# A change to a kernel

A Trainium2 kernel in raw Bass. Each change is traced through the code before it is run; then its result is given, and at the end why.

## The kernel

This version passes the check below. Parts that the changes do not touch are left out, as marked.

~~~python
import math
import concourse.bass as bass
from concourse import mybir
from contextlib import ExitStack
P = 128
F32 = mybir.dt.float32
BF16 = mybir.dt.bfloat16
I32 = mybir.dt.int32
ALU = mybir.AluOpType
ACT = mybir.ActivationFunctionType
AX = mybir.AxisListType
def gnn_ffn_program(nc, x, src, dst, edge_type, rel_w, h_bias, loop_w, wr, br, w1, b1, w2, b2, out):
    N, D = x.shape
    E = src.shape[0]
    R = rel_w.shape[0]
    H = w1.shape[1]
    KC = D // P
    HC = H // P
    NB = -(-N // P)
    LAST = N - (NB - 1) * P
# ... lines 21 to 25 left out
    J = 3
    EP = 128
    GE = J * EP
    WHOLE_PAIR = J * P
    PAIRS_FULL = E // WHOLE_PAIR
    SLOTS = 8
    RING = 14
    QUAD = 4
    STAGES = 2
    TURNS = (2, 3)
    LAG = 2
    AHEAD = 7
# ... lines 38 to 41 left out
    RAW_BATCH = 4
    RAW_KEPT = 3 * RAW_BATCH
    NG_FULL = E // GE
    NG = -(-E // GE)
    NGT = -(-NG // 8) * 8
    LOAD = 8
    CONSTS = 7
    GT = 5
# ... lines 50 to 52 left out
    OPEN = P + W
    WAIT_CLEAR = 3
    LOOP, LOOP_TAKE, CLOSE, CLEAR, RELATION, ENTER, DEVIATE, NORM = -1, 0, 1, 2, 2, 4, 5, 6
    TURN, TURN_TAKE, UP, GELU, DOWN, LEAVE = 7, 8, 9, 10, 12, 13
    TICKS = NG + LAG + LEAVE
    def closing_group(b):
# ... lines 59 to 62 left out
        return min(NG - 1, math.ceil((share * E + spread) / GE) - 1)
# ... lines 64 to 69 left out
    def raw_tiles(k):
        first = J * RAW_BATCH * k % (J * RAW_KEPT)
        return slice(first, first + J * RAW_BATCH)
    SIDED = sum(sided(g) for g in range(NG))
    closes = [closing_group(b) for b in range(NB)]
# ... lines 75 to 82 stand in the diff
    BANK = 512
    assert NB == NCH * CH and NCH % 2 == 1 and NGT <= GT * P and W * R == P
    ctx = ExitStack()
    with ctx:
        def sb(name, shape, dt=F32):
            return ctx.enter_context(nc.sbuf_tensor(name, shape, dt))
        def sem(name):
            return ctx.enter_context(nc.semaphore(name))
# ... lines 91 to 93 left out
        residual_chunks = residual.rearrange("(c v p) d -> c p v d", p=P, v=CH)
        acc = sb("acc", [P, NB, D])
        messages = sb("messages", [P, RING, J * D])
        rel_sb = sb("rel_sb", [P, KC, R * D])
# ... lines 98 to 104 stand in the diff
        hidden = sb("hidden", [P, HC, P])
        flat = acc[:, :, :].rearrange("p b d -> p (b d)")
        def edge_area(k):
            return flat[:, k * GT * GE:(k + 1) * GT * GE]
        src_s, type_s, dst_s = (edge_area(k).bitcast(I32).rearrange("p (t e) -> p t e", t=GT) for k in range(3))
        src_f, key_s = (edge_area(k).rearrange("p (t e) -> p t e", t=GT) for k in (3, 4))
        window = [GT * GT * GE]
        def window_area(n, dt=F32):
            a = flat[:, window[0]:window[0] + n]
            window[0] += n
            assert window[0] <= (NB - 1) * D
            return a if dt is F32 else a.bitcast(dt)
        gmin_i, block_i, offset_i, parity_i = (window_area(GT, I32) for _ in range(4))
# ... lines 118 to 151 left out
        ident = sb("ident", [P, P])
        iota0 = sb("iota0", [P, P])
        part = sb("part", [P, 1])
# ... lines 155 to 160 left out
        w_all = sb("w_all", [P, NB])
        one_rows = one[:, 0:1].broadcast_to([P, P])
        def areas(of):
            at = [0]
            def take(n, dt=F32):
                a = of[:, at[0]:at[0] + n]
                at[0] += n
                return a if dt is F32 else a.bitcast(dt)
            return take
        general_rows_sb, general_messages = (closed[:, h * KR // 2:(h + 1) * KR // 2, :].rearrange("p k n -> p (k n)")
                                             for h in range(2))
        early = areas(hidden[:, :, :].rearrange("p m n -> p (m n)"))
        edge_src, edge_type_i, edge_dst = (early(J, I32) for _ in range(3))
        edge_type_f, edge_dst_f, shifted = (early(J) for _ in range(3))
        of_relation = early(R)
        block_first = early(NB)
        chunk_stats = early(NB * 6).rearrange("p (c v s) -> p c v s", c=NCH, v=CH)
        chunk_moments = early(NB * 2).rearrange("p (c v s) -> p c v s", c=NCH, v=CH)
        chunk_deviation, chunk_rstd, chunk_shift = (early(NB).rearrange("p (c v) -> p c v", c=NCH) for _ in range(3))
        gmin, gspan = (early(GT) for _ in range(2))
# ... lines 181 to 197 stand in the diff
        consts = sem("consts")
        src_in = sem("src_in")
        edges_in = sem("edges_in")
# ... lines 201 to 257 left out
        ffn_step = sem("ffn_step")
# ... lines 259 to 265 left out
        ffn_done = sem("ffn_done")
# ... lines 267 to 274 left out
        general_shift = sem("general_shift")
        general_onehot = sem("general_onehot")
        general_summed = sem("general_summed")
# ... lines 278 to 286 stand in the diff
        rest = NG_FULL - full_tiles * P
        last_first = (NCH - 1) * CH
        last_whole = (N - last_first * P) // CH
        last_rest = N - last_first * P - last_whole * CH
        def quad(of, q):
            first, past = QUAD * q, min(QUAD * (q + 1), NB)
            return of[first * P:past * P, :].rearrange("(b p) d -> p b d", p=P), past - first
        block = ctx.enter_context(nc.Block())
        @block.sync
        def _(sp):
# ... lines 297 to 318 left out
            sp.dma_start(closed_rows[last_whole:last_whole + 1, 0:last_rest, :],
                         x[N - last_rest:N, :].rearrange("(p v) d -> p v d", p=1)).then_inc(x_last_in, 16)
# ... lines 321 to 448 left out
        def _(act):
# ... lines 450 to 503 left out
            def close(b):
                act.wait_ge(carried, b + 1)
                act.wait_ge(agg_ready, b + 1)
                for k in range(KC):
                    of = slice(k * R, (k + 1) * R)
# ... lines 509 to 533 left out
            def ffn_activate(b, half):
                if half == 0:
                    if b == 0:
                        act.wait_ge(small_in, 16 * 5)
                    act.wait_ge(ffn_up, b + 2)
                    act.wait_ge(ffn_down, b + 1)
                for m in range(half * HC // 2, (half + 1) * HC // 2):
                    last = nc.scalar.activation(hidden[:, m, :], banks[5 + m // 4][:, m % 4 * P:(m % 4 + 1) * P],
                                                ACT.Gelu_apprx_tanh, bias=b1_col[:, m:m + 1])
                if half == 1:
                    last.then_inc(ffn_gelu, 1)
            for g in range(TICKS):
# ... lines 546 to 568 left out
                if g - TURN_TAKE in closing:
                    b = closing[g - TURN_TAKE]
                    ffn_turn_take(b)
                    if b % QUAD == QUAD - 1 or b == NB - 1:
                        keep_residual(b // QUAD)
                if g - LOOP_TAKE in closing:
                    b = closing[g - LOOP_TAKE]
                    loop_take(b)
                    if b % QUAD == QUAD - 1:
                        load_normed(b // QUAD + 1)
# ... lines 579 to 594 stand in the diff
                pe.sem_inc(s, 1)
            pe.wait_ge(consts, CONSTS)
            def turn_tables(k):
                slab = (src_f, key_s)[k]
                pe.wait_ge((src_first_ready, keys_flat)[k], 1)
                for t in range(GT):
# ... lines 601 to 605 left out
                    for j in range(J):
                        last = nc.tensor.transpose(banks[n % 2][0:EP, j * P:(j + 1) * P], slab[:, t, j * EP:(j + 1) * EP], ident[:, :])
                    last.then_inc(slab_turned, 1)
# ... lines 609 to 612 left out
            nc.tensor.matmul(banks[0][:, 0:1], one_rows, bad[:, :], start=True, stop=True).then_inc(bad_total, 1)
            pe.wait_ge(offsets_ready, 1)
            for t in range(GT):
                last = nc.tensor.matmul(banks[(4, 7)[t // 4]][0:1, t % 4 * P:(t % 4 + 1) * P], offset_f[:, t:t + 1],
                                        ident[:, :], start=True, stop=True)
            last.then_inc(spread, 1)
            pe.wait_ge(tables_ready, 1)
            def general_pair(g):
                for j in range(J):
# ... lines 622 to 624 left out
                    for k in range(KC):
                        last = nc.tensor.transpose(banks[5][:, k * P:(k + 1) * P],
                                                   general_rows_sb[:, j * D + k * P:j * D + (k + 1) * P], ident[:, :])
                    last.then_inc(general_turned, 1)
                    pe.wait_ge(general_t, n + 1)
                    for q in range(4):
                        for k in range(KC):
                            last = nc.tensor.matmul(banks[q][:, :], normed_t[:, k, :], rel_sb[:, k, q * BANK:(q + 1) * BANK],
# ... lines 633 to 636 left out
                with pe.Fori(0, NB) as b:
                    n = g * NB + b
                    pe.wait_ge(general_onehot, n + 1)
                    for j in range(J):
                        last = nc.tensor.matmul(banks[4][:, 0:D], onehot[:, SLOTS - 1, j, :], general_messages[:, j * D:(j + 1) * D],
# ... lines 642 to 648 left out
            def sum_group(g):
# ... lines 650 to 658 left out
                for j in range(J):
# ... lines 660 to 662 left out
                    last = nc.tensor.matmul(banks[g % STAGES][:, 0:D], onehot[0:EP, g % SLOTS, j, :], rows,
                                            start=(j == 0), stop=(j == J - 1))
                last.then_inc(summed, 1)
            def turn_group(g):
# ... lines 667 to 669 left out
                for k in range(KC):
                    last = nc.tensor.transpose(banks[TURNS[g % 2]][:, k * P:(k + 1) * P],
                                               stage[:, g % STAGES, k * P:(k + 1) * P], ident[:, :])
                last.then_inc(turned, 1)
            def loop_turn(b):
# ... lines 675 to 677 left out
                for k in range(KC):
                    last = nc.tensor.transpose(banks[4][:, k * P:(k + 1) * P], normed_x[:, b % QUAD, k * P:(k + 1) * P], ident[:, :])
                last.then_inc(loop_turned, 1)
            def relation_products(b, k):
# ... lines 682 to 690 left out
                last = nc.tensor.matmul(banks[4][:, 0:D], normed_x_t[:, k, :], loop_sb[:, k, :],
                                        start=False, stop=(k == KC - 1))
                if k == KC - 1:
                    last.then_inc(agg_ready, 1)
            def ffn_turn(b):
                pe.wait_ge(ffn_norm, b + 1)
                for k in range(KC):
                    last = nc.tensor.transpose(banks[4][:, k * P:(k + 1) * P], normed[:, k * P:(k + 1) * P], ident[:, :])
                last.then_inc(ffn_turned, 1)
            def ffn_first(b, first=0, past=HC):
                if b == 0 and first == 0:
                    pe.wait_ge(ffn_w_in, 32)
                if first == 0:
                    pe.wait_ge(ffn_norm_t, b + 2)
                    pe.wait_ge(ffn_done, 2 * b + 1)
                for m in range(first, past):
                    for k in range(KC):
                        last = nc.tensor.matmul(banks[5 + m // 4][:, m % 4 * P:(m % 4 + 1) * P],
                                                w1_sb[:, k, m * P:(m + 1) * P], normed_t[:, k, :],
                                                start=(k == 0), stop=(k == KC - 1))
                if past == HC:
                    last.then_inc(ffn_up, 1)
            def ffn_second(b, first=0, past=HC):
                if first == 0:
                    pe.wait_ge(ffn_gelu, b + 2)
                for m in range(first, past):
                    last = nc.tensor.matmul(banks[5][:, 0:D], hidden[:, m, :], w2_sb[:, m, :],
# ... lines 718 to 723 stand in the diff
                if g < NG:
                    sum_group(g)
                for k in range(KC):
# ... lines 727 to 730 left out
                if g - LOOP in closing:
                    loop_turn(closing[g - LOOP])
                if closing.get(g - UP, NB - 1) < NB - 1:
# ... lines 734 to 754 stand in the diff
            count = {}
            for s in (agg_taken, ffn_done):
                dve.sem_inc(s, 1)
            def link(s, ins):
                count[s.name] = count.get(s.name, 0) + 1
                ins.then_inc(s, 1)
                dve.wait_ge(s, count[s.name])
            def moments_of(c):
# ... lines 763 to 765 left out
                dve.sem_inc(wait_carrier, 1)
                for v in range(CH):
                    V.bn_aggr(chunk_moments[:, c, v, :], chunk_stats[:, c, v, :]).then_inc(norm_step, 1)
            def factors_of(c):
# ... lines 770 to 772 left out
                V.scalar_tensor_tensor(chunk_shift[:, c, :], chunk_moments[:, c, :, 0], -1.0, chunk_rstd[:, c, :], ALU.mult, ALU.mult).then_inc(norm_scaled, 1)
            def raw_moments_of(k):
# ... lines 775 to 783 left out
                dve.sem_inc(wait_carrier, 1)
                for n in range(raw_tiles(k).start, raw_tiles(k).stop):
                    V.bn_aggr(raw_moments[:, n, :], raw_stats[:, n, :]).then_inc(raw_step, 1)
            def raw_factors_of(k):
# ... lines 788 to 791 left out
                V.scalar_tensor_tensor(raw_shift[:, tiles], raw_moments[:, tiles, 0], -1.0, raw_rstd[:, tiles], ALU.mult, ALU.mult).then_inc(raw_scaled, 1)
# ... lines 793 to 796 left out
            def index_stage():
# ... lines 798 to 801 left out
                whole = GT - 1
# ... lines 803 to 811 left out
            def ends_stage():
# ... lines 813 to 817 left out
                def past(of, numbers):
# ... lines 819 to 830 left out
            def order_stage():
# ... lines 832 to 836 left out
                dve.sem_inc(bad_ready, 1)
# ... lines 838 to 864 left out
            dve.wait_ge(bad_total, 1)
            row(V.tensor_scalar(regular[:, :], banks[0][:, 0:1], 0.0, None, ALU.is_equal))
            row(V.tensor_scalar(flag_i[:, :], regular[0:1, :], -1.0, 1.0, ALU.mult, ALU.add))
# ... lines 868 to 877 stand in the diff
                    built.then_inc(onehot_ready, 1)
            V.tensor_copy(columns, iota0[:, :]).then_inc(columns_ready, 1)
            dve.wait_ge(columns_ready, 1)
            dve.wait_ge(slab_taken, 2 * GT)
            build(0)
            dve.wait_ge(sums_clear, 1)
            flag = dve.value_load(flag_i[0:1, 0:1], min_val=0, max_val=1)
            with dve.If(flag > 0):
                dve.wait_ge(x_first_in, 16)
                dve.wait_ge(x_acc_in, 16 * (NB // QUAD))
                for s in (general_message, general_cast):
                    dve.sem_inc(s, 1)
                def general_pair(g):
# ... lines 891 to 894 left out
                    for j in range(J):
                        n = J * g + j
                        V.tensor_scalar(of_relation[:, :], iota0[:, 0:R], edge_type_f[:, j:j + 1], None, ALU.is_equal).then_inc(general_cast, 1)
                        dve.wait_ge(general_turned, n + 1)
                        V.tensor_copy(normed_t[:, :, :].rearrange("p k n -> p (k n)"), banks[5][:, 0:D]).then_inc(general_t, 1)
                        dve.wait_ge(general_products, n + 1)
                        for r in range(R):
# ... lines 902 to 907 left out
                            else:
                                ins = V.scalar_tensor_tensor(to, product, of_relation[:, r:r + 1], to, ALU.mult, ALU.add)
                            ins.then_inc(general_message if r == R - 1 else general_cast, 1)
                        dve.wait_ge(general_message, n + 2)
                        dve.sem_inc(wait_carrier, 1)
                    with dve.Fori(0, NB) as b:
# ... lines 914 to 918 left out
                        for j in range(J):
                            last = V.tensor_scalar(onehot[:, SLOTS - 1, j, :], iota0[:, :], shifted[:, j:j + 1], None, ALU.is_equal)
# ... lines 921 to 942 left out
            def carry(b):
# ... lines 944 to 946 left out
                V.tensor_tensor(sums[:, :, OPEN - slot:OPEN - slot + W], sums[:, :, slot + P:slot + P + W],
                                sums[:, :, OPEN - slot:OPEN - slot + W], ALU.add).then_inc(carried, 1)
            def step(b, n, ins):
                ins.then_inc(ffn_step, 1)
                dve.wait_ge(ffn_step, FFN_STEPS * b + n)
            def ffn_enter(b):
# ... lines 953 to 956 left out
                if b == QUAD:
                    dve.wait_ge(x_acc_in, 16 * (NB // QUAD))
                V.scalar_tensor_tensor(x1[:, :], banks[4][:, 0:D], SCALE, acc[:, b, :], ALU.mult, ALU.add).then_inc(agg_taken, 1)
# ... lines 960 to 962 left out
                V.bn_aggr(moments[:, :], stats[:, :]).then_inc(ffn_step, 1)
            def ffn_normalize(b):
                dve.wait_ge(ffn_step, FFN_STEPS * b + 3)
# ... lines 966 to 968 left out
                V.tensor_scalar(normed[:, :], x1[:, :], moments[:, 0:1], rstd[:, 0:1],
                                ALU.subtract, ALU.mult).then_inc(ffn_norm, 1)
                dve.wait_ge(ffn_norm, b + 1)
                if b and b % QUAD == 0:
                    dve.wait_ge(resid_stored, 16 * (b // QUAD))
                V.tensor_tensor(resid[:, b % QUAD, :], x1[:, :], normed[:, :], ALU.add).then_inc(resid_ready, 1)
                dve.wait_ge(resid_ready, b + 1)
                dve.sem_inc(ffn_step, 1)
                V.tensor_tensor_reduce(out=x1[:, :], in0=normed[:, :], in1=wr_b[:, :], scale=1.0, scalar=0.0,
                                       op0=ALU.mult, op1=ALU.add, accum_out=w_block[:, 0:1]).then_inc(ffn_step, 1)
                dve.wait_ge(ffn_step, FFN_STEPS * b + 6)
                V.tensor_scalar(w_all[:, b:b + 1], w_block[:, 0:1], br_b[:, 0:1], None, ALU.add).then_inc(ffn_step, 1)
            def ffn_leave(b):
                dve.wait_ge(ffn_step, FFN_STEPS * b + 7)
                dve.wait_ge(ffn_down, b + 2)
                V.tensor_tensor(acc[:, b, :], banks[5][:, 0:D], b2_b[:, :], ALU.add).then_inc(ffn_done, 1)
                dve.wait_ge(ffn_done, 2 * b + 2)
# ... lines 986 to 1001 stand in the diff
            raw_factors_of(1)
            build(3)
            for g in range(TICKS):
                n = g - LAG
                if 0 <= n < NG:
                    if n % LOAD == 0:
# ... lines 1008 to 1014 stand in the diff
                    raw_moments_of(2)
                if g == 5:
                    raw_factors_of(2)
# ... lines 1018 to 1022 left out
                    carry(closing[g])
                if g - ENTER in closing:
                    ffn_enter(closing[g - ENTER])
                if g - NORM in closing:
# ... lines 1027 to 1079 stand in the diff
                c, v = b // CH, b % CH
                if v == 0:
                    dve.wait_ge(resid_in[c], 16)
                V.scalar_tensor_tensor(acc[:, b, :], acc[:, b, :], keep[:, b:b + 1], residual_rows[c][:, v, :],
                                       ALU.mult, ALU.add).then_inc(output_ready, 1)
# ... lines 1085 to 1102 left out
~~~

## The check

Each version is built for the chip and then run in the instruction-level simulator with its race detector on. The run must end, and the outputs must be finite and agree with the reference within bounds. A version can fail by a data race, a semaphore race, a deadlock, NaN or inf, wrong values, a read of memory that it has not written, or a refusal by the build. The simulator fills memory that was never written with NaN and refuses most reads of bytes that still belong to an earlier tile. The race detector takes semaphore waits and drains, with what follows from them, as order. Queue order serves between TensorE's matmuls and transposes, except in the row-tile case below; on another engine it does not order a compute instruction's write after an earlier compute instruction's read, whatever the distance. It also counts as data races, when nothing orders them, two engines on one PSUM bank and 32-partition quadrant, reads included; two matmuls from different row tiles of one tiling mode into one bank and quadrant; and two Pool instructions in which different Q7 cores both read or both write the same 16 partitions, the cores being counted from each operand's start partition. A wait on an engine's compute instruction covers its earlier compute instructions. Most reads of SBUF or PSUM bytes last written under another tensor's name are refused, padding included.

## Change 1, to the kernel above

~~~diff
--- before.py
+++ after.py
@@ -75,8 +75,24 @@
     closed_at = {g: b for b, g in enumerate(closes)}
     closing = {g + LAG: b for b, g in enumerate(closes)}
     assert len(closing) == NB and NG % 2 == 0 and all(closes[b] + LEAVE < closes[b + 2] for b in range(NB - 2))
-    DVE_DIGITS = 10
+    LATE = 4
+    KNOWN = NB - LATE
+    OPEN_NODES = N - KNOWN * P
+    COLUMNS = 2 * LATE
+    DIGITS = 15
+    BYTES = 6
+    PACKED = 4
+    PACKS = -(-KNOWN // PACKED)
     SELECTED = max(1, int(0.5 * N)) - 1
+    TARGETS = (SELECTED - OPEN_NODES, SELECTED)
+    SORT = closes[KNOWN - 1] + LAG + NORM + 1
+    TIES = SORT + 16
+    BETWEEN = SORT + 18
+    PLACES = SORT + 20
+    UNPACK = PLACES + PACKS // 2 + 2
+    INSERT = UNPACK + 2
+    inserts = {INSERT: (0, 1), INSERT + 1: (2,), INSERT + 3: (3,), INSERT + 4: (4,), INSERT + 5: (5,), INSERT + 7: (6,)}
+    assert OPEN_NODES < SELECTED <= KNOWN * P and closes[NB - 1] + LAG + ENTER > INSERT + 7
     SCALE = 0.7071067811865476
     EPS = 1e-5
     FFN_STEPS = 7
@@ -98,7 +114,8 @@
         w1_sb = sb("w1_sb", [P, KC, H])
         w2_sb = sb("w2_sb", [P, HC, D])
         gather_rows = sb("gather_rows", [P, NGT, J], I32)
-        keys = sb("keys", [P, NGT, J], BF16)
+        key_tiles = sb("keys", [P, NGT * J], BF16)
+        keys = key_tiles[:, :].rearrange("p (g j) -> p g j", j=J)
         sums = sb("sums", [P, KR, 2 * OPEN])
         closed = sb("closed", [P, KR, P])
         onehot = sb("onehot", [P, SLOTS, J, P])
@@ -181,17 +198,43 @@
         raw_stats = early(RAW_KEPT * J * 6).rearrange("p (t s) -> p t s", s=6)
         raw_moments = early(RAW_KEPT * J * 2).rearrange("p (t s) -> p t s", s=2)
         raw_deviation, raw_rstd, raw_shift = (early(RAW_KEPT * J) for _ in range(3))
-        routing = sb("routing", [P, 15 * NB + P + 5 * 15 + 7 + 9 * NB + NB + 1])
+        sort_area = areas(gather_rows[:, 0:NG - 37, :].rearrange("p g j -> p (g j)").bitcast(F32))
+        compared = sort_area(2 * DIGITS * KNOWN)
+        pack_area = areas(gather_rows[:, 0:NG - 37, :].rearrange("p g j -> p (g j)").bitcast(F32))
+        payload = pack_area(KNOWN * LATE * BYTES // 2).bitcast(BF16).rearrange("p (b h c) -> p b h c", b=KNOWN, h=LATE)
+        key_bytes = pack_area(KNOWN * BYTES).rearrange("p (b c) -> p b c", b=KNOWN)
+        tile_masks = pack_area(KNOWN * LATE).rearrange("p (b h) -> p b h", b=KNOWN)
+        packs = [pack_area(PACKED * P // 2).bitcast(BF16).rearrange("p (b n) -> p b n", b=PACKED) for _ in range(2)]
+        beaten_area = areas(gather_rows[:, 0:NG - 37, :].rearrange("p g j -> p (g j)").bitcast(F32))
+        beaten = beaten_area(COLUMNS * P)
+        row_area = key_tiles[:, 0:(COLUMNS - 2) * P * 2].bitcast(F32)
+        kept_rows = [row_area[:, c * P:(c + 1) * P] for c in range(COLUMNS - 2)]
+        routing = sb("routing", [P, 2 * P + DIGITS * 9 + 16 + 7 * NB + 2 * KNOWN * 5 + 2 * (KNOWN + 1) + 4 * KNOWN + 12 * COLUMNS + LATE * BYTES + 32])
         rt = areas(routing)
-        compared = rt(15 * NB).rearrange("p (d b) -> p d b", d=15)
-        before = rt(P)
-        pick_counts, digits, candidates, reached, enough = (rt(15) for _ in range(5))
-        above_count, floor_, passed, quota, real, pad_key, minus = (rt(1) for _ in range(7))
-        tied, above, key_hi, key_lo, zeros, keep = (rt(NB) for _ in range(6))
+        before, lower = rt(P), rt(P)
+        digits = rt(DIGITS)
+        candidates, pick_counts, reached, enough = (rt(2 * DIGITS).rearrange("p (t d) -> p t d", t=2) for _ in range(4))
+        floors, passed, above_count, targets, quotas = (rt(2) for _ in range(5))
+        real, pad_weight = (rt(1) for _ in range(2))
+        key_hi, key_lo, node_no, keep = (rt(NB) for _ in range(4))
         key_i, sign_i, half_i = (rt(NB, I32) for _ in range(3))
-        tie_base = rt(NB + 1)
+        lows, tied, above, totals, ranked = (rt(2 * KNOWN).rearrange("p (t b) -> p t b", t=2) for _ in range(5))
+        bases = rt(2 * (KNOWN + 1)).rearrange("p (t b) -> p t b", t=2)
+        zeros, between, place = (rt(KNOWN) for _ in range(3))
+        place_i = rt(KNOWN, I32)
+        pieces = rt(LATE * BYTES).rearrange("p (h c) -> p h c", h=LATE)
+        weights = rt(COLUMNS)
+        weight_bits = weights.bitcast(I32)
+        column_i, column_sign = (rt(COLUMNS, I32) for _ in range(2))
+        parts_of = rt(3 * COLUMNS).rearrange("p (k c) -> p k c", k=3)
+        chosen = rt(3 * COLUMNS).rearrange("p (k c) -> p k c", k=3)
+        rank, more, picked_one = (rt(COLUMNS) for _ in range(3))
+        last_parts, last_one = rt(3), rt(3)
         banks = [ctx.enter_context(nc.psum_tensor(f"bank{i}", [P, BANK], F32)) for i in range(8)]
         columns = banks[7][:, 0:P]
+        exchange = banks[7][:, P:BANK]
+        packed_out = banks[7][:, BANK - LATE * BYTES:BANK]
+        turned_rows = [banks[7][:, P * (1 + c % 3):P * (2 + c % 3)] for c in range(COLUMNS)]
         pads_set = sem("pads_set")
         acc_pad_set = sem("acc_pad_set")
         node_pad_set = sem("node_pad_set")
@@ -278,9 +321,12 @@
         general_added = sem("general_added")
         pick_step = sem("pick_step")
         counts_in = sem("counts_in")
-        candidates_ready = sem("candidates_ready")
-        signs_in = sem("signs_in")
         counts_out = sem("counts_out")
+        pack_ready = sem("pack_ready")
+        pack_summed = sem("pack_summed")
+        weights_ready = sem("weights_ready")
+        row_turned = sem("row_turned")
+        inserted = sem("inserted")
         output_ready = sem("output_ready")
         written = sem("written")
         full_tiles = NG_FULL // P
@@ -579,16 +625,8 @@
                 for half in range(2):
                     if closing.get(g - GELU - half, NB - 1) < NB - 1:
                         ffn_activate(closing[g - GELU - half], half)
-            def digit_signs(r, keys):
-                act.wait_ge(candidates_ready, r + 1)
-                for d in range(DVE_DIGITS, 15):
-                    last = nc.scalar.activation(compared[:, d, :], keys, ACT.Sign, bias=candidates[:, d:d + 1], scale=-1.0,
-                                                accum_out=pick_counts[:, d:d + 1])
-                last.then_inc(signs_in, 1)
-            for r in range(8):
-                digit_signs(r, (key_hi, key_lo)[r // 4][:, :])
-                if r in (4, 5):
-                    ffn_activate(NB - 1, r - 4)
+            for half in range(2):
+                ffn_activate(NB - 1, half)
         @block.tensor
         def _(pe):
             for s in (ffn_turned, ffn_up, ffn_down, agg_ready):
@@ -718,6 +756,46 @@
                                             start=(m == 0), stop=(m == HC - 1))
                 if past == HC:
                     last.then_inc(ffn_down, 1)
+            def total_counts(r):
+                pe.wait_ge(counts_in, r + 1)
+                nc.tensor.matmul(exchange[:, 0:2 * DIGITS], one_rows, pick_counts.rearrange("p t d -> p (t d)"),
+                                 start=True, stop=True).then_inc(counts_out, 1)
+            def prefix(k, of, n, at):
+                pe.wait_ge(counts_in, k + 1)
+                nc.tensor.matmul(exchange[:, at:at + n], one_rows, of, start=True, stop=True)
+                return nc.tensor.matmul(exchange[:, at + n:at + 2 * n], before[:, :], of, start=True, stop=True)
+            def sum_pack(n):
+                pe.wait_ge(pack_ready, n + 1)
+                for b in range(PACKED * n, min(PACKED * (n + 1), KNOWN)):
+                    last = nc.tensor.matmul(packed_out, packs[n % 2][:, b % PACKED, :], payload[:, b, :, :].rearrange("p h c -> p (h c)"),
+                                            start=(b == 0), stop=(b == KNOWN - 1))
+                last.then_inc(pack_summed, 1)
+            def turn_row(c):
+                if c in (3, 6, 7):
+                    pe.wait_ge(inserted, c)
+                nc.tensor.transpose(turned_rows[c], weights[:, c:c + 1].broadcast_to([P, P]), ident[:, :]).then_inc(row_turned, 1)
+            def select_known(g):
+                if SORT < g < TIES and (g - SORT) % 2 == 1:
+                    total_counts((g - SORT) // 2)
+                if g == TIES + 1:
+                    prefix(8, tied.rearrange("p t b -> p (t b)"), 2 * KNOWN, 2)
+                    nc.tensor.matmul(exchange[:, 0:2], one_rows, above_count, start=True, stop=True).then_inc(counts_out, 1)
+                if g == BETWEEN + 1:
+                    prefix(9, between, KNOWN, 0).then_inc(counts_out, 1)
+                if PLACES < g < UNPACK:
+                    for n in (2 * (g - PLACES) - 2, 2 * (g - PLACES) - 1):
+                        if n < PACKS:
+                            sum_pack(n)
+                if g == INSERT - 1:
+                    pe.wait_ge(weights_ready, 1)
+                    for c in range(3):
+                        turn_row(c)
+                if g == INSERT + 2:
+                    for c in range(3, 6):
+                        turn_row(c)
+                if g == INSERT + 6:
+                    pe.wait_ge(weights_ready, 2)
+                    turn_row(6)
             for g in range(TICKS):
                 if LAG <= g < NG + LAG:
                     turn_group(g - LAG)
@@ -734,21 +812,13 @@
                     ffn_first(closing[g - UP])
                 if closing.get(g - DOWN, NB - 1) < NB - 1:
                     ffn_second(closing[g - DOWN])
-            for r in range(8):
-                if 1 <= r < 5:
-                    ffn_first(NB - 1, (r - 1) * HC // 4, r * HC // 4)
-                elif r >= 6:
-                    ffn_second(NB - 1, (r - 6) * HC // 4, (r - 5) * HC // 4)
-                pe.wait_ge(counts_in, r + 1)
-                nc.tensor.matmul(banks[0][:, 0:DVE_DIGITS], one_rows, pick_counts[:, 0:DVE_DIGITS], start=True, stop=True)
-                pe.wait_ge(signs_in, r + 1)
-                nc.tensor.matmul(banks[0][:, DVE_DIGITS:15], minus[:, 0:1].broadcast_to([P, P]), pick_counts[:, DVE_DIGITS:15],
-                                 start=True, stop=True).then_inc(counts_out, 1)
-            pe.wait_ge(counts_in, 9)
-            nc.tensor.matmul(banks[0][:, 0:1], one_rows, above_count[:, :], start=True, stop=True)
-            nc.tensor.matmul(banks[1][:, 0:NB], one_rows, tied[:, :], start=True, stop=True)
-            nc.tensor.matmul(banks[2][:, 0:NB], before[:, :], tied[:, :], start=True, stop=True).then_inc(counts_out, 1)
-            ffn_second(NB - 1, HC // 2, HC)
+                select_known(g)
+            pe.wait_ge(weights_ready, 3)
+            turn_row(COLUMNS - 1)
+            pe.wait_ge(counts_in, 11)
+            nc.tensor.matmul(exchange[:, 2 * P:2 * P + 3], one_rows, last_parts, start=True, stop=True).then_inc(counts_out, 1)
+            ffn_first(NB - 1)
+            ffn_second(NB - 1)
         @block.vector
         def _(dve):
             V = nc.vector
@@ -868,10 +938,10 @@
             position_stage()
             raw_factors_of(0)
             dve.sem_inc(tables_ready, 1)
-            def build(q):
+            def build(q, numbers=columns):
                 u = 2 * q % SLOTS
                 built = V.tensor_tensor(onehot[0:EP, u:u + 2, :, :].rearrange("p u j c -> p (u j) c"),
-                                        columns[0:EP, :].unsqueeze(1).broadcast_to([EP, 2 * J, P]),
+                                        numbers[0:EP, :].unsqueeze(1).broadcast_to([EP, 2 * J, P]),
                                         keys[0:EP, 2 * q:2 * q + 2, :].rearrange("p g j -> p (g j)").unsqueeze(2).broadcast_to([EP, 2 * J, P]),
                                         ALU.is_equal)
                 if q < 2:
@@ -986,16 +1056,176 @@
                 V.tensor_scalar(acc[:, b, :], acc[:, b, :], w_all[:, b:b + 1],
                                 None, ALU.mult).then_inc(ffn_done, 1)
             def routing_constants():
-                link(pick_step, V.tensor_scalar(before[:, :], iota0[:, :], part[:, 0:1], None, ALU.is_gt))
-                link(pick_step, V.memset(zeros[:, :], 0.0))
-                link(pick_step, V.tensor_scalar(real[:, :], part[:, :], float(LAST), None, ALU.is_lt))
-                link(pick_step, V.tensor_scalar(pad_key[:, :], real[:, :], 40000.0, -40000.0, ALU.mult, ALU.add))
-                link(pick_step, V.tensor_scalar(digits[:, :], iota0[:, 0:15], 1.0, None, ALU.add))
-                link(pick_step, V.memset(tie_base[:, 0:1], 0.0))
-                link(pick_step, V.memset(floor_[:, :], -32768.5))
-                link(pick_step, V.memset(minus[:, :], -1.0))
-                link(pick_step, V.memset(enough[:, 0:DVE_DIGITS], float(SELECTED)))
-                link(pick_step, V.memset(enough[:, DVE_DIGITS:15], float(2 * SELECTED - P * NB)))
+                for k in range(2):
+                    V.memset(enough[:, k, :], float(TARGETS[k])).then_inc(pick_step, 1)
+                    V.memset(targets[:, k:k + 1], float(TARGETS[k])).then_inc(pick_step, 1)
+                    V.memset(bases[:, k, 0:1], 0.0).then_inc(pick_step, 1)
+                count[pick_step.name] = count.get(pick_step.name, 0) + 6
+                link(pick_step, V.tensor_scalar(before, iota0[:, :], part[:, 0:1], None, ALU.is_gt))
+                link(pick_step, V.tensor_scalar(lower, iota0[:, :], part[:, 0:1], None, ALU.is_lt))
+                link(pick_step, V.memset(zeros, 0.0))
+                link(pick_step, V.tensor_scalar(real, part[:, :], float(LAST), None, ALU.is_lt))
+                link(pick_step, V.tensor_scalar(pad_weight, real, 3.0e38, -3.0e38, ALU.mult, ALU.add))
+                link(pick_step, V.tensor_scalar(digits, iota0[:, 0:DIGITS], 1.0, None, ALU.add))
+                link(pick_step, V.tensor_scalar(node_no, iota0[:, 0:NB], float(P), part[:, 0:1], ALU.mult, ALU.add))
+                for c in range(LATE):
+                    link(pick_step, V.tensor_copy(parts_of[:, 2, LATE + c:LATE + c + 1], node_no[:, KNOWN + c:KNOWN + c + 1]))
+            def keys_of(first, past):
+                bits = w_all[:, first:past].bitcast(I32)
+                sign, key, half = sign_i[:, first:past], key_i[:, first:past], half_i[:, first:past]
+                link(pick_step, V.tensor_scalar(sign, bits, 31, 0x7FFFFFFF, ALU.arith_shift_right, ALU.bitwise_and))
+                link(pick_step, V.tensor_tensor(key, bits, sign, ALU.bitwise_xor))
+                link(pick_step, V.tensor_scalar(half, key, 16, None, ALU.arith_shift_right))
+                link(pick_step, V.tensor_copy(key_hi[:, first:past], half))
+                link(pick_step, V.tensor_scalar(half, key, 0xFFFF, None, ALU.bitwise_and))
+                link(pick_step, V.tensor_copy(key_lo[:, first:past], half))
+            def ask(r):
+                step = float(1 << (12 - 4 * (r % 4)))
+                link(pick_step, V.scalar_tensor_tensor(candidates, digits.unsqueeze(1).broadcast_to([P, 2, DIGITS]), step,
+                                                       floors.unsqueeze(2).broadcast_to([P, 2, DIGITS]), ALU.mult, ALU.add))
+                for t in range(2):
+                    of = key_hi[:, 0:KNOWN] if r < 4 else lows[:, t, :]
+                    n = t * DIGITS * KNOWN
+                    last = V.tensor_tensor(compared[:, n:n + DIGITS * KNOWN].rearrange("p (d b) -> p d b", d=DIGITS),
+                                           of.unsqueeze(1).broadcast_to([P, DIGITS, KNOWN]),
+                                           candidates[:, t, :].unsqueeze(2).broadcast_to([P, DIGITS, KNOWN]), ALU.is_ge)
+                    last.then_inc(pick_step, 1)
+                count[pick_step.name] += 2
+                dve.wait_ge(pick_step, count[pick_step.name])
+                V.tensor_reduce(pick_counts.rearrange("p t d -> p (t d)"), compared.rearrange("p (d b) -> p d b", b=KNOWN),
+                                AX.X, ALU.add).then_inc(counts_in, 1)
+            def answer(r):
+                step = float(1 << (12 - 4 * (r % 4)))
+                dve.wait_ge(counts_out, r + 1)
+                link(pick_step, V.tensor_tensor(reached.rearrange("p t d -> p (t d)"), exchange[:, 0:2 * DIGITS],
+                                                enough.rearrange("p t d -> p (t d)"), ALU.is_ge))
+                link(pick_step, V.tensor_reduce(passed, reached, AX.X, ALU.add))
+                link(pick_step, V.scalar_tensor_tensor(floors, passed, step, floors, ALU.mult, ALU.add))
+            def low_halves():
+                link(pick_step, V.tensor_scalar(floors, floors, 0.5, None, ALU.add))
+                high, low = key_hi[:, 0:KNOWN], key_lo[:, 0:KNOWN]
+                for t in range(2):
+                    link(pick_step, V.tensor_scalar(tied[:, t, :], high, floors[:, t:t + 1], None, ALU.is_equal))
+                    link(pick_step, V.tensor_scalar(above[:, t, :], high, floors[:, t:t + 1], 65537.0, ALU.is_gt, ALU.mult))
+                    link(pick_step, V.scalar_tensor_tensor(lows[:, t, :], low, 1.0, tied[:, t, :], ALU.add, ALU.mult))
+                link(pick_step, V.tensor_tensor(lows, lows, above, ALU.add))
+                link(pick_step, V.tensor_scalar(lows, lows, -1.0, None, ALU.add))
+                link(pick_step, V.memset(floors, -0.5))
+            def ties():
+                link(pick_step, V.tensor_scalar(floors, floors, 0.5, None, ALU.add))
+                for t in range(2):
+                    link(pick_step, V.tensor_scalar(above[:, t, :], lows[:, t, :], floors[:, t:t + 1], None, ALU.is_gt))
+                    link(pick_step, V.tensor_scalar(tied[:, t, :], lows[:, t, :], floors[:, t:t + 1], None, ALU.is_equal))
+                V.tensor_reduce(above_count, above, AX.X, ALU.add).then_inc(counts_in, 1)
+            def in_between():
+                dve.wait_ge(counts_out, 9)
+                link(pick_step, V.scalar_tensor_tensor(quotas, exchange[:, 0:2], -1.0, targets, ALU.mult, ALU.add))
+                link(pick_step, V.tensor_copy(totals.rearrange("p t b -> p (t b)"), exchange[:, 2:2 + 2 * KNOWN]))
+                for t in range(2):
+                    link(pick_step, V.tensor_tensor_scan(bases[:, t, 1:KNOWN + 1], totals[:, t, :], zeros, 0.0, ALU.add, ALU.add))
+                link(pick_step, V.tensor_tensor(ranked, exchange[:, 2 + 2 * KNOWN:2 + 4 * KNOWN].rearrange("p (t b) -> p t b", t=2),
+                                                bases[:, :, 0:KNOWN], ALU.add))
+                for t in range(2):
+                    link(pick_step, V.scalar_tensor_tensor(ranked[:, t, :], ranked[:, t, :], quotas[:, t:t + 1], tied[:, t, :], ALU.is_lt, ALU.mult))
+                link(pick_step, V.tensor_tensor(ranked, ranked, above, ALU.add))
+                V.tensor_tensor(between, ranked[:, 1, :], ranked[:, 0, :], ALU.subtract).then_inc(counts_in, 1)
+                for c in range(4):
+                    link(pick_step, V.tensor_scalar(half_i[:, 0:KNOWN], key_i[:, 0:KNOWN], 24 - 8 * c, 0xFF, ALU.arith_shift_right, ALU.bitwise_and))
+                    link(pick_step, V.tensor_copy(key_bytes[:, :, c], half_i[:, 0:KNOWN]))
+                link(pick_step, V.tensor_copy(key_bytes[:, :, 4], iota0[:, 0:KNOWN]))
+                link(pick_step, V.tensor_scalar(key_bytes[:, :, 5], zeros, part[:, 0:1], None, ALU.add))
+            def places_of():
+                dve.wait_ge(counts_out, 10)
+                link(pick_step, V.tensor_copy(totals[:, 0, :], exchange[:, 0:KNOWN]))
+                link(pick_step, V.tensor_tensor_scan(bases[:, 0, 1:KNOWN + 1], totals[:, 0, :], zeros, 0.0, ALU.add, ALU.add))
+                link(pick_step, V.tensor_tensor(place, exchange[:, KNOWN:2 * KNOWN], bases[:, 0, 0:KNOWN], ALU.add))
+                link(pick_step, V.tensor_copy(place_i, place))
+                link(pick_step, V.tensor_scalar(half_i[:, 0:KNOWN], place_i, 7, None, ALU.logical_shift_right))
+                link(pick_step, V.tensor_copy(totals[:, 1, :], half_i[:, 0:KNOWN]))
+                link(pick_step, V.tensor_scalar(half_i[:, 0:KNOWN], place_i, P - 1, None, ALU.bitwise_and))
+                link(pick_step, V.tensor_copy(place, half_i[:, 0:KNOWN]))
+                link(pick_step, V.scalar_tensor_tensor(place, place, 1.0, between, ALU.add, ALU.mult))
+                link(pick_step, V.tensor_scalar(place, place, -1.0, None, ALU.add))
+                for h in range(LATE):
+                    link(pick_step, V.tensor_scalar(tile_masks[:, :, h], totals[:, 1, :], float(h), None, ALU.is_equal))
+                link(pick_step, V.tensor_tensor(payload, tile_masks.unsqueeze(3).broadcast_to([P, KNOWN, LATE, BYTES]),
+                                                key_bytes.unsqueeze(2).broadcast_to([P, KNOWN, LATE, BYTES]), ALU.mult))
+            def build_pack(n):
+                b, past = PACKED * n, min(PACKED * (n + 1), KNOWN)
+                if n >= 2:
+                    dve.wait_ge(pack_summed, n - 1)
+                V.tensor_tensor(packs[n % 2][:, 0:past - b, :], iota0[:, :].unsqueeze(1).broadcast_to([P, past - b, P]),
+                                place[:, b:past].unsqueeze(2).broadcast_to([P, past - b, P]), ALU.is_equal).then_inc(pack_ready, 1)
+            def unpack():
+                dve.wait_ge(pack_summed, PACKS)
+                early = slice(0, LATE)
+                link(pick_step, V.tensor_copy(pieces.rearrange("p h c -> p (h c)"), packed_out))
+                link(pick_step, V.scalar_tensor_tensor(parts_of[:, 0, early], pieces[:, :, 0], 256.0, pieces[:, :, 1], ALU.mult, ALU.add))
+                link(pick_step, V.scalar_tensor_tensor(parts_of[:, 1, early], pieces[:, :, 2], 256.0, pieces[:, :, 3], ALU.mult, ALU.add))
+                link(pick_step, V.scalar_tensor_tensor(parts_of[:, 2, early], pieces[:, :, 4], float(P), pieces[:, :, 5], ALU.mult, ALU.add))
+                link(pick_step, V.tensor_copy(column_i[:, early], parts_of[:, 0, early]))
+                link(pick_step, V.tensor_copy(column_sign[:, early], parts_of[:, 1, early]))
+                link(pick_step, V.tensor_scalar(column_i[:, early], column_i[:, early], 16, None, ALU.logical_shift_left))
+                link(pick_step, V.tensor_tensor(column_i[:, early], column_i[:, early], column_sign[:, early], ALU.bitwise_or))
+                link(pick_step, V.tensor_scalar(column_sign[:, early], column_i[:, early], 16, None, ALU.arith_shift_right))
+                link(pick_step, V.tensor_copy(parts_of[:, 0, early], column_sign[:, early]))
+                link(pick_step, V.tensor_scalar(column_sign[:, early], column_i[:, early], 31, 0x7FFFFFFF, ALU.arith_shift_right, ALU.bitwise_and))
+                link(pick_step, V.tensor_tensor(weight_bits[:, early], column_i[:, early], column_sign[:, early], ALU.bitwise_xor))
+                last = weights[:, LATE - 1:LATE]
+                link(pick_step, V.tensor_scalar(last, last, real, pad_weight, ALU.mult, ALU.add))
+                dve.wait_ge(ffn_step, FFN_STEPS * (KNOWN + 2))
+                V.tensor_copy(weights[:, LATE:LATE + 2], w_all[:, KNOWN:KNOWN + 2]).then_inc(weights_ready, 1)
+            def insert(c):
+                dve.wait_ge(row_turned, c + 1)
+                row_c = turned_rows[c]
+                if c < COLUMNS - 2:
+                    link(pick_step, V.tensor_copy(kept_rows[c], row_c))
+                if c:
+                    whole = beaten[:, 0:c * P]
+                    link(pick_step, V.tensor_tensor(whole.rearrange("p (c n) -> p c n", c=c), row_c.unsqueeze(1).broadcast_to([P, c, P]),
+                                                    weights[:, 0:c].unsqueeze(2).broadcast_to([P, c, P]), ALU.is_gt))
+                    link(pick_step, V.tensor_reduce(more[:, 0:c], whole.rearrange("p (c n) -> p c n", c=c), AX.X, ALU.add))
+                    link(pick_step, V.tensor_tensor(rank[:, 0:c], rank[:, 0:c], more[:, 0:c], ALU.add))
+                    n = min(c, COLUMNS - 2) * P
+                    link(pick_step, V.tensor_scalar(beaten[:, 0:n], row_area[:, 0:n], weights[:, c:c + 1], None, ALU.is_ge))
+                if c == COLUMNS - 1:
+                    link(pick_step, V.tensor_scalar(beaten[:, (c - 1) * P:c * P], turned_rows[c - 1], weights[:, c:c + 1], None, ALU.is_ge))
+                own = beaten[:, c * P:(c + 1) * P]
+                link(pick_step, V.scalar_tensor_tensor(own, row_c, weights[:, c:c + 1], lower, ALU.is_equal, ALU.mult))
+                link(pick_step, V.scalar_tensor_tensor(own, row_c, weights[:, c:c + 1], own, ALU.is_gt, ALU.add))
+                link(pick_step, V.tensor_reduce(rank[:, c:c + 1], beaten[:, 0:(c + 1) * P], AX.X, ALU.add))
+                dve.sem_inc(inserted, 1)
+            def select_known(g):
+                if g == SORT:
+                    dve.wait_ge(ffn_step, FFN_STEPS * KNOWN)
+                    keys_of(0, KNOWN)
+                    link(pick_step, V.memset(floors, -32768.5))
+                    ask(0)
+                if SORT < g <= TIES and (g - SORT) % 2 == 0:
+                    r = (g - SORT) // 2
+                    answer(r - 1)
+                    if r == 4:
+                        low_halves()
+                    if r < 8:
+                        ask(r)
+                    else:
+                        ties()
+                if g == BETWEEN:
+                    in_between()
+                if g == PLACES:
+                    places_of()
+                if PLACES <= g < UNPACK - 1:
+                    for n in (2 * (g - PLACES), 2 * (g - PLACES) + 1):
+                        if n < PACKS:
+                            build_pack(n)
+                if g == UNPACK:
+                    unpack()
+                if g in inserts:
+                    for c in inserts[g]:
+                        insert(c)
+                if g == INSERT + 4:
+                    dve.wait_ge(ffn_step, FFN_STEPS * (NB - 1))
+                    V.tensor_copy(weights[:, COLUMNS - 2:COLUMNS - 1], w_all[:, NB - 2:NB - 1]).then_inc(weights_ready, 1)
             build(1)
             raw_moments_of(1)
             build(2)
@@ -1008,7 +1238,7 @@
                         places = load_places(n)
                     add_group(n, places)
                     if n % 2 == 1 and n + AHEAD < NG:
-                        build((n + AHEAD) // 2)
+                        build((n + AHEAD) // 2, columns if g < SORT else iota0)
                 if g == 0:
                     routing_constants()
                 if g == 3:
@@ -1027,53 +1257,29 @@
                     ffn_normalize(closing[g - NORM])
                 if closing.get(g - LEAVE, NB - 1) < NB - 2:
                     ffn_leave(closing[g - LEAVE])
+                select_known(g)
             dve.wait_ge(ffn_step, FFN_STEPS * NB)
-            w_bits = w_all[:, :].bitcast(I32)
-            link(pick_step, V.tensor_scalar(sign_i[:, :], w_bits, 31, 0x7FFFFFFF, ALU.arith_shift_right, ALU.bitwise_and))
-            link(pick_step, V.tensor_tensor(key_i[:, :], w_bits, sign_i[:, :], ALU.bitwise_xor))
-            link(pick_step, V.tensor_scalar(half_i[:, :], key_i[:, :], 16, None, ALU.arith_shift_right))
-            link(pick_step, V.tensor_copy(key_hi[:, :], half_i[:, :]))
-            link(pick_step, V.tensor_scalar(half_i[:, :], key_i[:, :], 0xFFFF, None, ALU.bitwise_and))
-            link(pick_step, V.tensor_copy(key_lo[:, :], half_i[:, :]))
-            link(pick_step, V.tensor_scalar(key_hi[:, NB - 1:NB], key_hi[:, NB - 1:NB], real[:, 0:1], pad_key[:, 0:1], ALU.mult, ALU.add))
-            def radix_round(r, keys, shift):
-                V.tensor_scalar(candidates[:, :], digits[:, :], float(1 << shift), floor_[:, 0:1], ALU.mult, ALU.add).then_inc(candidates_ready, 1)
-                dve.wait_ge(candidates_ready, r + 1)
-                link(pick_step, V.tensor_tensor(compared[:, 0:DVE_DIGITS, :], keys.unsqueeze(1).broadcast_to([P, DVE_DIGITS, NB]),
-                                                candidates[:, 0:DVE_DIGITS].unsqueeze(2).broadcast_to([P, DVE_DIGITS, NB]), ALU.is_ge))
-                V.tensor_reduce(pick_counts[:, 0:DVE_DIGITS], compared[:, 0:DVE_DIGITS, :], AX.X, ALU.add).then_inc(counts_in, 1)
-                if r == 0:
+            V.tensor_scalar(weights[:, COLUMNS - 1:COLUMNS], w_all[:, NB - 1:NB], real, pad_weight, ALU.mult, ALU.add).then_inc(weights_ready, 1)
+            keys_of(KNOWN, NB)
+            link(pick_step, V.tensor_copy(parts_of[:, 0, LATE:COLUMNS], key_hi[:, KNOWN:NB]))
+            link(pick_step, V.tensor_copy(parts_of[:, 1, LATE:COLUMNS], key_lo[:, KNOWN:NB]))
+            insert(COLUMNS - 1)
+            link(pick_step, V.tensor_scalar(picked_one, rank, float(OPEN_NODES - 1), None, ALU.is_equal))
+            link(pick_step, V.tensor_tensor(chosen, parts_of, picked_one.unsqueeze(1).broadcast_to([P, 3, COLUMNS]), ALU.mult))
+            V.tensor_reduce(last_parts, chosen, AX.X, ALU.add).then_inc(counts_in, 1)
+            dve.wait_ge(counts_out, 11)
+            link(pick_step, V.tensor_copy(last_one, exchange[:, 2 * P:2 * P + 3]))
+            link(pick_step, V.tensor_scalar(keep, node_no, last_one[:, 2:3], None, ALU.is_le))
+            link(pick_step, V.scalar_tensor_tensor(keep, key_lo, last_one[:, 1:2], keep, ALU.is_equal, ALU.mult))
+            link(pick_step, V.scalar_tensor_tensor(keep, key_lo, last_one[:, 1:2], keep, ALU.is_gt, ALU.add))
+            link(pick_step, V.scalar_tensor_tensor(keep, key_hi, last_one[:, 0:1], keep, ALU.is_equal, ALU.mult))
+            link(pick_step, V.scalar_tensor_tensor(keep, key_hi, last_one[:, 0:1], keep, ALU.is_gt, ALU.add))
+            dve.wait_ge(ffn_done, 2 * NB - 3)
+            for b in range(NB):
+                if b == QUAD:
                     ffn_leave(NB - 2)
-                dve.wait_ge(counts_out, r + 1)
-                link(pick_step, V.tensor_tensor(reached[:, :], banks[0][:, 0:15], enough[:, :], ALU.is_ge))
-                link(pick_step, V.tensor_reduce(passed[:, :], reached[:, :], AX.X, ALU.add))
-                link(pick_step, V.scalar_tensor_tensor(floor_[:, :], passed[:, :], float(1 << shift), floor_[:, :], ALU.mult, ALU.add))
-            for r in range(4):
-                radix_round(r, key_hi[:, :], 12 - 4 * r)
-            link(pick_step, V.tensor_scalar(floor_[:, :], floor_[:, :], 0.5, None, ALU.add))
-            link(pick_step, V.tensor_scalar(above[:, :], key_hi[:, :], floor_[:, 0:1], 65536.0, ALU.is_gt, ALU.mult))
-            link(pick_step, V.tensor_scalar(tied[:, :], key_hi[:, :], floor_[:, 0:1], None, ALU.is_equal))
-            link(pick_step, V.tensor_scalar(key_lo[:, :], key_lo[:, :], 1.0, None, ALU.add))
-            link(pick_step, V.tensor_tensor(key_lo[:, :], key_lo[:, :], tied[:, :], ALU.mult))
-            link(pick_step, V.tensor_tensor(key_lo[:, :], key_lo[:, :], above[:, :], ALU.add))
-            link(pick_step, V.tensor_scalar(key_lo[:, :], key_lo[:, :], -1.0, None, ALU.add))
-            link(pick_step, V.memset(floor_[:, :], -0.5))
-            for r in range(4):
-                radix_round(4 + r, key_lo[:, :], 12 - 4 * r)
-            link(pick_step, V.tensor_scalar(floor_[:, :], floor_[:, :], 0.5, None, ALU.add))
-            link(pick_step, V.tensor_scalar(above[:, :], key_lo[:, :], floor_[:, 0:1], None, ALU.is_gt))
-            link(pick_step, V.tensor_scalar(tied[:, :], key_lo[:, :], floor_[:, 0:1], None, ALU.is_equal))
-            V.tensor_reduce(above_count[:, :], above[:, :], AX.X, ALU.add).then_inc(counts_in, 1)
-            dve.wait_ge(counts_out, 9)
-            link(pick_step, V.tensor_scalar(quota[:, :], banks[0][:, 0:1], -1.0, float(SELECTED), ALU.mult, ALU.add))
-            link(pick_step, V.tensor_copy(key_hi[:, :], banks[1][:, 0:NB]))
-            link(pick_step, V.tensor_tensor_scan(tie_base[:, 1:NB + 1], key_hi[:, :], zeros[:, :], 0.0, ALU.add, ALU.add))
-            link(pick_step, V.tensor_tensor(keep[:, :], banks[2][:, 0:NB], tie_base[:, 0:NB], ALU.add))
-            link(pick_step, V.tensor_scalar(keep[:, :], keep[:, :], quota[:, 0:1], None, ALU.is_lt))
-            link(pick_step, V.tensor_tensor(keep[:, :], keep[:, :], tied[:, :], ALU.mult))
-            link(pick_step, V.tensor_tensor(keep[:, :], keep[:, :], above[:, :], ALU.add))
-            dve.wait_ge(ffn_done, 2 * NB - 1)
-            for b in range(NB):
+                if b == NB - 2:
+                    dve.wait_ge(ffn_done, 2 * NB - 1)
                 if b == NB - 1:
                     ffn_leave(b)
                     dve.wait_ge(ffn_done, 2 * NB + 1)
~~~

### Trace

1. The diff in order.
 - Constants: `LATE = 4`, `KNOWN`, two `TARGETS`, and the tick schedule SORT through INSERT.
 - `keys` becomes a view of `key_tiles`.
 - `compared`, `payload`, `key_bytes`, `packs` and `beaten` go over `gather_rows[:, 0:NG - 37]`; `kept_rows` goes over the first 1536 bf16 of `key_tiles`.
 - `routing` is laid out again; `exchange`, `packed_out` and `turned_rows` go in bank 7.
 - Semaphores `pack_ready`, `pack_summed`, `weights_ready`, `row_turned`, `inserted` are added; `candidates_ready` and `signs_in` go.
 - ACT: `digit_signs` is removed. PE: `select_known(g)` per tick, with the last FFN after it. DVE: `build` takes `numbers`; the selection moves into the ticks; the tail is shorter.

2. Does `routing` hold its parts? 2P for `before` and `lower`; 15 + 4·30 = 135 = 9·DIGITS; small scalars 10 + 2 = 12 of 16; 7·NB; 10·KNOWN + 2(KNOWN+1) + 4·KNOWN; pieces 24; 8 + 16 + 24 + 24 + 24 = 96 = 12·COLUMNS; `last_parts` and `last_one` 6 of 32. It fits.

3. Do the counts pair? `ask(0..7)` raise `counts_in` to 8, `ties` to 9, `in_between` to 10, the tail to 11. PE waits r+1 for r = 0..7, then 9, 10, 11, and raises `counts_out` once each. DVE asks r=0 at SORT, PE totals at SORT+1, DVE answers at SORT+2; the last total is at SORT+15 and the answer at SORT+16 = TIES. PE's prefix at TIES+1 precedes BETWEEN, and the one at BETWEEN+1 precedes PLACES. No cycle there.

4. Packs: DVE builds n=0,1 at PLACES; PE sums them at PLACES+1; n=2 waits `pack_summed` ≥ 1, which that PE tick gives. With PACKS=11, UNPACK=PLACES+7: DVE ticks PLACES..PLACES+5 cover n=0..11, PE ticks PLACES+1..PLACES+6 likewise. `unpack` waits for PACKS. The accumulation in `packed_out` starts at b=0 and stops at KNOWN-1, with no other `start=True` on bank 7 between, so the `has_written` bits survive, as the Trainium skill's PSUM page requires. Closed.

5. Does bank 7 collide? `columns` is read by DVE builds only while `g < SORT`; at SORT the build takes `iota0`, and the first PE write waits `counts_in` 1, raised after those builds. `answer`, `in_between` and `places_of` read `exchange` under `link`, and the next PE write waits on a later DVE increment. That order is closed.

6. `turn_row(0..2)` run together at INSERT-1, yet `insert(0)` waits only `row_turned` ≥ 1 and then reads bank 7. Could PE still be writing row 1 or 2? The PSUM page counts a TensorE write against a VectorE read of one bank as a collision. At tick INSERT, DVE first runs `add_group(INSERT - 2, ...)`. Its input comes from `turn_group(g - LAG)`, issued by PE at the head of tick INSERT, after `select_known(INSERT-1)`; matmuls complete in order. A wait there on `turned` covers rows 1 and 2. The body of `add_group` is left out, so this rests on the data flow. Rows 3..5 follow the same shape: turned at INSERT+2, inserted from INSERT+3. INSERT < NG-2 by the assertion, so the groups still exist. Row 6 is a single transpose after `inserted` ≥ 6, and row 7 comes after 7.

7. Slots: c%3. Row 3 replaces row 0 after `inserted` 3, whose value was copied to `kept_rows`. Row 7 uses slot 1; `insert(7)` also reads `turned_rows[6]` in slot 0, intact. The final matmul writes `exchange[:, 2P:2P+3]`, bank columns 384..386, after `counts_in` 11. Fine.

8. `kept_rows` over keys: c=0 covers groups 0..85, c=5 covers up to 511. Builds at tick g read group g-2+7 and the next, so by INSERT, near the end, they read late groups; `row_area` needs NGT of at least 512 to exist. The `row_turned` wait follows PE matmuls that consumed earlier one-hots, and the links on DVE cover earlier reads. The name stays "keys".

9. `compared` over `gather_rows`: it lies within groups up to NG-38, so it is enough that these have been gathered by SORT. `add_group(SORT-2)` follows their sums if SORT ≥ NG-36. The assertion forces SORT below NG-26-PACKS//2. The exact SORT depends on left-out lines and sizes; the two bounds leave room. `pack_area` follows `compared` after `counts_out` 9, and `beaten` follows after `pack_summed` PACKS. All three are one tensor, so the name test holds.

10. Could DVE wait on itself? `unpack` waits `FFN_STEPS * (KNOWN + 2)` and INSERT+4 waits `FFN_STEPS * (NB - 1)`, both raised by DVE in `ffn_normalize`. Blocks must normalise by then: closes[NB-2]+8 ≤ INSERT+4. In terms of closes[NB-5], INSERT+4 is +37+PACKS//2, so three blocks may span 29+PACKS//2 groups. The assertion bounds only the last block, from the other side. For spacing near 11 and PACKS near 11, 33 against 34 holds; the true sizes are not printed. This stays a possible hang, not a shown one.

11. Arithmetic: `between` has exactly OPEN_NODES ones, 3·128+LAST, so four columns with the last masked by `real`. Bytes up to 255 and partition numbers are exact in bf16. The inverse key (shift, or, xor) restores the weight bits. Ranks: an earlier column wins ties by `is_ge`, a later by `is_gt`, within a column by `lower`. Rank OPEN_NODES-1 is the last selected. `keep` compares high half, low half, then node number, which selects SELECTED nodes as before. `chosen` multiplies pad entries by 0; pads sit below every real weight.

12. The tail: `ffn_first(NB - 1)` waits `ffn_done` 2NB-1, given by `ffn_leave(NB - 2)` at b=QUAD, which needs `ffn_down` NB from the ticks. The first outputs wait 2NB-3, already reached. ACT's two halves wait `ffn_up` NB+1, and `ffn_leave(NB-1)` waits `ffn_down` NB+1. No cycle.

13. Operands: each VectorE instruction has at most one PSUM tensor; `payload`'s widest pattern has three free dimensions. The six unlinked memsets are covered by the next `link`, whose count includes them.

14. No certain fault was found. The riskiest new access is the bank-7 read in `insert(0)`, ordered by the turn of group INSERT-2 behind the transposes; then the self-wait at INSERT+4 and the reuse of `gather_rows`. The forecast is a pass, with a race or hang as the residue.

Verdict before the run: it passes the check (chance of passing: 73 in 100).

### Result

The version passed the check. It also gave the right result on a Trainium2 chip.

## Why change 1 passed

A near version failed with a data race:

~~~text
RaceCondition: Single-core race (core 0)
READ(acc) without proper synchronization with prior op WRITE(acc) which is DVE instruction #1983, but this READ is only synchronized with DVE instructions through #1982.
Prior Instruction I-32308 : DVE TensorScalarPtr wait:S[ffn_done]>=96 out=[dt.float32@acc_set+12032:[[12544, 128], [1, 256]]] in=[dt.float32@acc_set+12032:[[12544, 128], [1, 256]], dt.float32@w_all_set+47:[[49, 128], [1, 1]]] op0=AluOpType.mult reverse0=False op1=AluOpType.bypass reverse1=False apply_transpose=False is_tensor_scalar_addr=False is_scalar_tensor_tensor=False is_tensor_tensor_scan=False negate_second_output=False  update:S[ffn_done]++1
[cut]
~~~

From that version to this one:

~~~diff
--- before.py
+++ after.py
@@ -1275,7 +1275,10 @@
             link(pick_step, V.scalar_tensor_tensor(keep, key_hi, last_one[:, 0:1], keep, ALU.is_equal, ALU.mult))
             link(pick_step, V.scalar_tensor_tensor(keep, key_hi, last_one[:, 0:1], keep, ALU.is_gt, ALU.add))
+            dve.wait_ge(ffn_done, 2 * NB - 3)
             for b in range(NB):
                 if b == QUAD:
                     ffn_leave(NB - 2)
+                if b == NB - 2:
+                    dve.wait_ge(ffn_done, 2 * NB - 1)
                 if b == NB - 1:
                     ffn_leave(b)
~~~

The output loop reads `acc[:, b, :]`, and `ffn_leave(NB - 2)` now runs inside it at `b == QUAD`. That function ends with an unwaited multiply into `acc[:, b, :]`; its own `dve.wait_ge(ffn_done, 2 * b + 2)` covers only the add.

The message fixes the numbers. `w_all` has pitch 49, so NB = 49; offset 12032 with D = 256 is block 47, NB - 2. The named write waits for 96 = 2·47 + 2 and raises `ffn_done` to 97. The near version had no wait for 97 on DVE before block 47 is read (PE's `ffn_first(NB - 1)` does wait for it), and its read of `acc` was ordered only through #1982, one instruction short. The reader is likely the loop's `V.scalar_tensor_tensor` at b = 47, whose id is not printed.

Here `dve.wait_ge(ffn_done, 2 * NB - 1)`, 97, stands at `b == NB - 2`. The added wait for 95 covers blocks 0 to 46, which later `pick_step` links already order, so 97 is what decides. Before the change, the same wait for 97 stood in front of the whole loop.

The rule is in the message and the Trainium skill's Vector engine page: a read after a write on VectorE needs synchronization, here a semaphore wait. The page measured stale reads without one between two consecutive VectorE instructions, and found that one intervening instruction also removed them; here the instructions of blocks 4 to 46 stand between, so the check refuses the near version on order alone. The passing version was right on the chip; the near version's chip run is not shown.

The trace in hindsight. The forecast was right. Step 12 came nearest: it places `ffn_leave(NB - 2)` at b=QUAD and says "The first outputs wait 2NB-3", but tests only for a cycle. The wait for 2NB-1 on DVE before block 47 is read, the line that decides, is never named.

Step 4 is false in "With PACKS=11" and "UNPACK=PLACES+7": KNOWN = 45, so PACKS = 12 and UNPACK = PLACES+8. Its conclusion survives. Step 10 carries the 11; its bound is 35, not 34.

Step 6 rests on the left-out body of `add_group`, step 9 on unprinted sizes. The result settles the hang doubted in step 10 and the reuse of `gather_rows` for the tested input; the passing version shows neither.

To carry over. When a change moves a late write on VectorE into the loop that reads the same buffer, count the semaphore after that write's last instruction and check that a wait for that value stands before the read of that block.
